# A change to a kernel

A Trainium2 kernel in Tile for eight cores. Each change is traced through the code before it is run; then its result is given, and at the end why.

## The inputs

From the reference program:

~~~python
kernel_name = 'mk_macaron_d1_jaxref_r8_7b8864'
_drawn_inputs = setup_float32
def setup_float32(seed: int=0):
    np.random.seed(seed)
    _w = jnp.asarray
    def _L0_attn_setup():
        import jax, jax.numpy as jnp
        import numpy as np
        B, S, E, H, G = (2, 256, 256, 16, 4)
        D = E // H
        key = jax.random.key(0)
        ks = jax.random.split(key, 7)
        scale = 1.0 / np.sqrt(E)
        x = jax.random.normal(ks[0], (B, S, E), dtype=jnp.float32)
        Wq = jax.random.normal(ks[1], (H, E, D), dtype=jnp.float32) * scale
        bq = jax.random.normal(ks[2], (H, D), dtype=jnp.float32) * 0.02
        Wk = jax.random.normal(ks[3], (G, E, D), dtype=jnp.float32) * scale
        bk = jax.random.normal(ks[4], (G, D), dtype=jnp.float32) * 0.02
        Wv = jax.random.normal(ks[5], (G, E, D), dtype=jnp.float32) * scale
        bv = jax.random.normal(ks[6], (G, D), dtype=jnp.float32) * 0.02
        return {'x': x, 'Wq': Wq, 'bq': bq, 'Wk': Wk, 'bk': bk, 'Wv': Wv, 'bv': bv}
    _L0_attn_in = _L0_attn_setup()
    def _L0_ffn_setup():
        import jax, jax.numpy as jnp
        import numpy as np
        H, I, E = (256, 512, 8)
        B, S = (2, 256)
        key = jax.random.key(0)
        ks = jax.random.split(key, 5)
        scale = 0.02
        return {'hidden_states': jax.random.normal(ks[0], (B, S, H), dtype=jnp.float32), 'router_w': jax.random.normal(ks[1], (H, E), dtype=jnp.float32) * scale, 'gate_w': jax.random.normal(ks[2], (E, H, I), dtype=jnp.float32) * scale, 'up_w': jax.random.normal(ks[3], (E, H, I), dtype=jnp.float32) * scale, 'down_w': jax.random.normal(ks[4], (E, I, H), dtype=jnp.float32) * scale}
    _L0_ffn_in = _L0_ffn_setup()
    _d = {'L0_attn_x': _L0_attn_in['x'], 'L0_attn_Wq': _L0_attn_in['Wq'], 'L0_attn_bq': _L0_attn_in['bq'], 'L0_attn_Wk': _L0_attn_in['Wk'], 'L0_attn_bk': _L0_attn_in['bk'], 'L0_attn_Wv': _L0_attn_in['Wv'], 'L0_attn_bv': _L0_attn_in['bv'], 'L0_ffn_router_w': _L0_ffn_in['router_w'], 'L0_ffn_gate_w': _L0_ffn_in['gate_w'], 'L0_ffn_up_w': _L0_ffn_in['up_w'], 'L0_ffn_down_w': _L0_ffn_in['down_w']}
    _x0 = _d['L0_attn_x']
    _d['L0_attn_x'] = jax.random.normal(jax.random.fold_in(jax.random.key(0), 1), (8, 256, 256), dtype=_x0.dtype)
    del _x0
    return _d
def setup_float32(seed=0):
    import zlib
    import numpy as np
    out = dict(_drawn_inputs(seed))
    spreads = {}
    factors = {'L0_attn_bq': 8.0,
     'L0_attn_bk': 8.0,
     'L0_ffn_router_w': 4.376,
     'L0_ffn_gate_w': 4.08,
     'L0_ffn_up_w': 4.045,
     'L0_ffn_down_w': 4.043}
    for name, (base, spread) in spreads.items():
        noise = np.random.default_rng([zlib.crc32(name.encode()), seed]).standard_normal(out[name].shape)
        drawn = base * np.exp(spread * noise) if base else spread * noise
        out[name] = jnp.asarray(drawn.astype(out[name].dtype))
    for name, factor in factors.items():
        out[name] = (out[name] * factor).astype(out[name].dtype)
    return out
def setup_inputs():
    return {k: jnp.asarray(v).astype(jnp.bfloat16) for k, v in setup_float32(0).items()}
~~~

## The kernel

This version passes the check below. Parts that the changes do not touch are left out, as marked.

~~~python
import concourse.bass as bass
from concourse import mybir
from concourse.libnrt import ArmIdentity, get_dma_mask_from_physical
from concourse.replica_groups import get_hbm_peer
F32 = mybir.dt.float32
F16 = mybir.dt.float16
BF = mybir.dt.bfloat16
U32 = mybir.dt.uint32
I32 = mybir.dt.int32
A = mybir.AluOpType
ACT = mybir.ActivationFunctionType
AX = mybir.AxisListType
E = mybir.EngineType
P = 128
CAP = 64
SCAP = 32
DEPTH = 4
NE = 8
def input_shard_spec():
    half = ("hbm", None, None)
    return {
        "L0_attn_x": (("core_a", "core_b", "hbm"), None, None),
        "L0_ffn_gate_w": half,
        "L0_ffn_up_w": half,
        "L0_ffn_down_w": half,
    }
def kernel(tc, ins, outs):
# ... lines 28 to 32 left out
    ) as pp:
        def pa(dt=F32, n=512, name="pa"):
            return pp.tile([P, n], dt, name=name, tag="pa", bufs=4)
        def pl(k, name="pl"):
            return pp.tile([P, 512], F32, name=name, tag=f"pl{k}", bufs=1)
        x0 = wp.tile([P, 2, 256], BF, name="x0")
        nc.sync.dma_start(out=x0[:], in_=x_d[0].rearrange("(t p) h -> p t h", p=P))
        rwb = wp.tile([P, 2, NE], BF, name="rwb")
        nc.scalar.dma_start(out=rwb[:], in_=ins["L0_ffn_router_w"].rearrange("(p j) e -> p j e", j=2))
        gate = [wp.tile([P, 4, 2, 512], BF, name=f"gate{k}") for k in range(2)]
        up = [wp.tile([P, 4, 2, 512], BF, name=f"up{k}") for k in range(2)]
        down = [wp.tile([P, 4, 4, 256], BF, name=f"down{k}") for k in range(2)]
        sync_dep = mybir.DependencyInfo(mybir.DependencyClass.Sync, mybir.DependencyReason.DATA)
        loads = []
        def load(out, in_):
            d = nc.sync.dma_start(out=out, in_=in_)
            if len(loads) >= DEPTH:
                tc.add_manual_dep(d.ins, loads[-DEPTH].ins.name, sync_dep, reason="pace")
            loads.append(d)
# ... lines 52 to 55 left out
        wqc = wp.tile([P, 16, 2, 16], BF, name="wqc")
        wkc = wp.tile([P, 4, 2, 16], BF, name="wkc")
        wv = wp.tile([P, 4, 2, 16], BF, name="wv")
# ... lines 59 to 61 left out
        bq4 = wp.tile([P, 4, 32], BF, name="bq4")
        bvr = wp.tile([P, 64], BF, name="bvr")
        onesf = wp.tile([P, P], F32, name="onesf")
        nc.vector.memset(onesf[:], 1.0)
        zer = wp.tile([P, 512], F16, name="zer")
        nc.vector.memset(zer[:], 0.0)
        mones = wp.tile([P, P], BF, name="mones")
        nc.vector.memset(mones[:], -1.0 / 256.0)
        ones16 = wp.tile([P, 256], F16, name="ones16")
        nc.vector.memset(ones16[:], 1.0)
        big16 = wp.tile([P, P], F16, name="big16")
        nc.gpsimd.memset(big16[:], 64.0)
        mhalf = wp.tile([P, 1], F32, name="mhalf")
        nc.gpsimd.memset(mhalf[:], -0.5)
        two16 = wp.tile([P, P], F16, name="two16")
        nc.gpsimd.memset(two16[:], 2.0)
        mean16 = wp.tile([P, P], F16, name="mean16")
        nc.gpsimd.memset(mean16[:], 1.0 / 128.0)
        epst = wp.tile([P, 1], F32, name="epst")
        nc.vector.memset(epst[:], 1e-5)
        def diag(dt, name):
            t = wp.tile([P, P], dt, name=name)
            nc.gpsimd.affine_select(
                out=t[:], in_=onesf[:], pattern=[[-1, P]], compare_op=A.is_equal, fill=0.0, base=0, channel_multiplier=1
            )
            return t
        idb = diag(BF, "idb")
        tri = wp.tile([P, P], F16, name="tri")
# ... lines 90 to 92 left out
        iota8 = wp.tile([P, NE], F32, name="iota8")
# ... lines 94 to 96 left out
        off8 = wp.tile([P, NE], F16, name="off8")
# ... lines 98 to 100 left out
        iota_l = wp.tile([P, 12, CAP], F16, name="iota_l")
        for lo, n in ((0, 8), (8, 4)):
# ... lines 103 to 111 left out
        iota = wp.tile([P, NE, CAP], F16, name="iota")
# ... lines 113 to 115 left out
        keep = wp.tile([P, 4, P], F16, name="keep")
# ... lines 117 to 121 left out
        tsel = wp.tile([P, 4, P], F16, name="tsel")
# ... lines 123 to 130 left out
        wq = wp.tile([P, 2, 4, 4, 32], BF, name="wq")
        wk = wp.tile([P, 2, 4, 32], BF, name="wk")
        nc.gpsimd.memset(wq[:], 0.0)
        nc.gpsimd.memset(wk[:], 0.0)
        kbd = wp.tile([P, 4, 256], F16, name="kbd")
        nc.gpsimd.memset(kbd[:], 0.0)
        vau = wp.tile([P, 2, 4, 17], F16, name="vau")
        nc.gpsimd.memset(vau[:], 1.0)
        def pad_attention_weights():
            for j in range(2):
                nc.gpsimd.tensor_copy(
                    out=wq[:, j, :, :, 0:16], in_=wqc[:].rearrange("p (g t) j d -> p j t g d", t=4)[:, j]
                )
                nc.gpsimd.tensor_copy(out=wk[:, j, :, 0:16], in_=wkc[:, :, j])
        rwf = wp.tile([P, 2, NE], F32, name="rwf")
        rwh = wp.tile([P, 2, NE], BF, name="rwh")
        rwl = wp.tile([P, 2, NE], BF, name="rwl")
        def prepare_router():
            ncs_ps = pa(name="ncs_ps")
            for j in range(2):
                nc.tensor.matmul(ncs_ps[:, 0:NE], lhsT=mones[:], rhs=rwb[:, j], start=j == 0, stop=j == 1)
            nc.vector.tensor_tensor(
                out=rwf[:], in0=rwb[:], in1=ncs_ps[:, 0:NE].unsqueeze(1).to_broadcast([P, 2, NE]), op=A.add
            )
            nc.vector.tensor_copy(out=rwh[:], in_=rwf[:])
            nc.vector.tensor_tensor(out=rwl[:], in0=rwf[:], in1=rwh[:], op=A.subtract)
        class Norm:
            def __init__(self, tag=""):
                self.st = sp.tile([P, 2, 6], F32, name=tag + "st")
                self.mv = sp.tile([P, 2, 2], F32, name=tag + "mv")
                self.lnv = sp.tile([P, 2], F32, name=tag + "lnv")
                self.rstd = sp.tile([P, 2], F32, name=tag + "rstd")
                self.xn = sp.tile([P, 2, 256], F16, name=tag + "xn")
            def bn(self, x, t):
                nc.vector.bn_stats(out=self.st[:, t], in_=x[:, t])
            def aggr(self, t):
                nc.vector.bn_aggr(out=self.mv[:, t], in_=self.st[:, t])
            def stats(self, x, t):
                self.bn(x, t)
                self.aggr(t)
            def scale(self, lo, hi):
                nc.scalar.activation(out=self.lnv[:, lo:hi], in_=self.mv[:, lo:hi, 1], func=ACT.Ln, bias=epst[:])
                nc.scalar.activation(out=self.rstd[:, lo:hi], in_=self.lnv[:, lo:hi], func=ACT.Exp, scale=-0.5)
            def scale_pool(self, t):
                vpe = sp.tile([P, 1], F32, name="vpe")
                nc.gpsimd.tensor_scalar(
                    out=vpe[:], in0=self.mv[:, t, 1:2], scalar1=1e-5, scalar2=None, op0=A.add
                )
                nc.gpsimd.tensor_tensor(out=self.rstd[:, t : t + 1], in0=vpe[:], in1=mhalf[:], op=A.pow)
            def on_pool(self, x, t):
                nc.gpsimd.tensor_scalar(
                    out=self.xn[:, t], in0=x[:, t], scalar1=self.mv[:, t, 0:1], scalar2=self.rstd[:, t : t + 1],
                    op0=A.subtract, op1=A.mult,
                )
            def on_dve(self, x, t):
                nc.vector.tensor_scalar(
                    out=self.xn[:, t], in0=x[:, t], scalar1=self.mv[:, t, 0:1], scalar2=self.rstd[:, t : t + 1],
                    op0=A.subtract, op1=A.mult,
                )
        def warm(wm, n, cols=512):
            for _ in range(n):
                nc.tensor.matmul(wm[:, 0:cols], lhsT=zer[:, 0:P], rhs=zer[:, 0:cols], start=True, stop=True)
        class Route:
            def __init__(self, x, xdt, ident, rws, nrm, split=False, tag=""):
                self.x, self.xdt, self.ident, self.rws, self.nrm, self.split = x, xdt, ident, rws, nrm, split
                self.cap = SCAP if split else CAP
                self.xT = sp.tile([P, 2, 2, P], xdt, name=tag + "xT")
                self.m8 = sp.tile([P, 2, 8], F32, name=tag + "m8")
                self.ix = sp.tile([P, 2, 8], U32, name=tag + "ix")
                self.oh = sp.tile([P, 2, NE], F16, name=tag + "oh")
                self.cj = sp.tile([P, 2, NE], F32, name=tag + "cj")
                self.code = sp.tile([P, 2], F32, name=tag + "code")
                self.disp = sp.tile([P, 2 + split, NE, self.cap], F16, name=tag + f"disp{self.cap}")
                self.dT = sp.tile([P, 2 + split, NE * self.cap // P, P], F16, name=tag + f"dT{self.cap}")
                self.over = sp.tile([P, NE], F16, name=tag + "over")
                self.lg, self.cd = {}, {}
            def room(self, lo, hi, ps=None):
                n = hi - lo
                ps = ps or pa(name="rt_ps")
                self.lg[lo] = ps[:, 0 : n * NE].rearrange("p (t e) -> p t e", t=n)
                self.cd[lo] = ps[:, 256 : 256 + n * NE].rearrange("p (t e) -> p t e", t=n)
            def transpose(self, t, ps, on_act):
                v = ps[:].bitcast(self.xdt)[:, 0:256].rearrange("p (j n) -> p j n", j=2)
                for j in range(2):
                    nc.tensor.transpose(v[:, j], self.x[:, t, bass.ds(j, P, step=2)], self.ident[:])
                if on_act:
                    nc.scalar.copy(out=self.xT[:, t], in_=v)
                else:
                    nc.vector.tensor_copy(out=self.xT[:, t], in_=v)
            def logits(self, lo, hi):
                terms = [(j, rw) for j in range(2) for rw in self.rws]
                for t in range(lo, hi):
                    for i, (j, rw) in enumerate(terms):
                        nc.tensor.matmul(
                            self.lg[lo][:, t - lo], lhsT=self.xT[:, t, j], rhs=rw[:, j], start=i == 0,
                            stop=i == len(terms) - 1,
                        )
            def pick(self, lo, hi):
                for t in range(lo, hi):
                    nc.vector.max(out=self.m8[:, t], in_=self.lg[lo][:, t - lo])
                for t in range(lo, hi):
                    nc.vector.max_index(out=self.ix[:, t], in_max=self.m8[:, t], in_values=self.lg[lo][:, t - lo])
                nc.vector.tensor_tensor(
                    out=self.oh[:, lo:hi], in0=iota8[:].unsqueeze(1).to_broadcast([P, hi - lo, NE]),
                    in1=self.ix[:, lo:hi, 0:1].to_broadcast([P, hi - lo, NE]), op=A.is_equal,
                )
            def rank(self, lo, hi):
                for t in range(lo, hi):
                    cd = self.cd[lo][:, t - lo]
                    nc.tensor.matmul(cd, lhsT=ones16[:, 0:P], rhs=off8[:], start=True, stop=False)
                    if t and self.split:
                        nc.tensor.matmul(cd, lhsT=mean16[:], rhs=self.over[:], start=False, stop=False)
                    elif t:
                        nc.tensor.matmul(cd, lhsT=ones16[:, 0:P], rhs=self.oh[:, 0], start=False, stop=False)
                    nc.tensor.matmul(cd, lhsT=tri[:], rhs=self.oh[:, t], start=False, stop=True)
            def codes(self, lo, hi):
                nc.vector.tensor_tensor(out=self.cj[:, lo:hi], in0=self.cd[lo], in1=self.oh[:, lo:hi], op=A.mult)
                nc.vector.tensor_reduce(out=self.code[:, lo:hi], in_=self.cj[:, lo:hi], axis=AX.X, op=A.add)
            def spill(self, ps):
                nc.tensor.matmul(ps[:, 0:NE], lhsT=ones16[:, 0:P], rhs=self.oh[:, 0], start=True, stop=True)
                nc.vector.tensor_scalar(
                    out=self.over[:], in0=ps[:, 0:NE], scalar1=float(-SCAP), scalar2=0.0, op0=A.add, op1=A.max
                )
            def spilled(self, eng):
                eng.tensor_scalar(
                    out=self.code[:, 0:1], in0=self.code[:, 0:1], scalar1=float(-SCAP), scalar2=None, op0=A.add
                )
                self.dispatch(2, 0, NE, 0, eng)
            def dispatch(self, k, lo, hi, t=None, eng=None):
                t = k if t is None else t
                (eng or nc.vector).tensor_scalar(
                    out=self.disp[:, k, lo:hi], in0=iota[:, lo:hi, 0 : self.cap], scalar1=self.code[:, t : t + 1],
                    scalar2=None, op0=A.is_equal,
                )
            def slots(self, hf, dst, act):
                ex = slice(hf * 4, hf * 4 + 4)
                ps = [pl(2 * hf + j, name=f"xs_ps{j}") for j in range(2)]
# ... lines 268 to 278 left out
            def slots_of(self, k, t, ps, start, stop):
                for j in range(2):
                    nc.tensor.matmul(
                        ps[j], lhsT=self.nrm.xn[:, t, bass.ds(j, P, step=2)], rhs=self.disp[:, k], start=start, stop=stop
                    )
            def back(self, t, on_act, ps=None):
                ps = ps or pa(F16, 1024, name="dT_ps")
                n = NE * self.cap // P
                d = self.disp[:, t].rearrange("p e c -> p (e c)")
                v = ps[:, 0 : n * P].rearrange("p (k n) -> p k n", k=n)
                for k in range(n):
                    nc.tensor.transpose(v[:, k], d[:, k * P : (k + 1) * P], id16[:])
                if on_act:
                    nc.scalar.copy(out=self.dT[:, t], in_=v)
                else:
                    nc.vector.tensor_copy(out=self.dT[:, t], in_=v)
            def prob(self):
                mlg = sp.tile([P, 2], F32, name="mlg")
                nc.vector.tensor_tensor(out=mlg[:], in0=self.m8[:, :, 0], in1=self.nrm.rstd[:], op=A.mult)
                th = sp.tile([P, 2], F32, name="th")
                nc.scalar.activation(out=th[:], in_=mlg[:], func=ACT.Tanh, scale=0.5)
                self.sc = sp.tile([P, 2], F32, name="sc")
                nc.vector.tensor_scalar(out=self.sc[:], in0=th[:], scalar1=1.0, scalar2=0.25, op0=A.add, op1=A.mult)
        def gate_up(i, src, col):
# ... lines 303 to 311 left out
            sg = sp.tile([P, 4, CAP], F32, name="sg", bufs=3)
            nc.scalar.activation(out=sg[:], in_=gu[:, 0], func=ACT.Silu)
            h = sp.tile([P, 4, CAP], F16, name="h", bufs=8)
            nc.vector.tensor_tensor(out=h[:], in0=sg[:], in1=gu[:, 1], op=A.mult)
            return h
        def ffn_down(k, dst, on_act, pairs):
            y_ps = pl(k, name=f"y_ps{k}")
            for c in range(4):
                for r, i, h in pairs:
                    nc.tensor.matmul(
                        y_ps[CAP * r : CAP * (r + 1), 0:256], lhsT=h[:, c], rhs=down[i // 4][:, i % 4, c], start=c == 0,
                        stop=c == 3,
                    )
            if on_act:
                nc.scalar.copy(out=dst[:], in_=y_ps[:, 0:256])
            else:
                nc.vector.tensor_copy(out=dst[:], in_=y_ps[:, 0:256])
        def gate_up2(i, src, ps=None):
            ps = ps or pa(name="gu_ps")
            gu = ps[:].rearrange("p (k e m c) -> p k e m c", k=2, e=2, m=4)
            for e in range(2):
                for k, w in ((0, gate), (1, up)):
                    for m in range(4):
                        for j in range(2):
                            nc.tensor.matmul(
                                gu[:, k, e, m], lhsT=w[(i + e) // 4][:, (i + e) % 4, j, m * P : (m + 1) * P],
                                rhs=src[:, j, (i + e) * SCAP : (i + e + 1) * SCAP], start=j == 0, stop=j == 1,
                            )
            sg = sp.tile([P, 2, 4, SCAP], F32, name="sg2", bufs=3)
            nc.scalar.activation(
                out=sg[:].rearrange("p e m c -> p (e m c)"), in_=ps[:, 0:256], func=ACT.Silu
            )
            h = sp.tile([P, 2, 4, SCAP], F16, name="h2", bufs=8)
            nc.vector.tensor_tensor(
                out=h[:].rearrange("p e m c -> p (e m c)"), in0=sg[:].rearrange("p e m c -> p (e m c)"),
                in1=ps[:, 256:512], op=A.mult,
            )
            return h
        def down2(b, hs, ps, dst, on_act):
            for c in range(4):
                for r in range(4):
                    nc.tensor.matmul(
                        ps[SCAP * r : SCAP * (r + 1), 0:256], lhsT=hs[r // 2][:, r % 2, c], rhs=down[b][:, r, c],
                        start=c == 0, stop=c == 3,
                    )
            if on_act:
                nc.scalar.copy(out=dst[:], in_=ps[:, 0:256])
            else:
                nc.vector.tensor_copy(out=dst[:], in_=ps[:, 0:256])
        def unpermute2(rt, parts, ps):
            terms = [(d, k, ys[k]) for d, ys in parts for k in range(2)]
            for n, (d, k, y) in enumerate(terms):
                nc.tensor.matmul(
                    ps[:, 0:256], lhsT=rt.dT[:, d, k], rhs=y[:], start=n == 0, stop=n == len(terms) - 1
                )
        def evacuate(dst, ps, act=(0, 1)):
            for j in range(2):
                if j in act:
                    nc.scalar.copy(out=dst[:, j], in_=ps[j])
                else:
                    nc.vector.tensor_copy(out=dst[:, j], in_=ps[j])
        def unpermute(rt, slots, first, o_ps=None):
            o_ps = o_ps or [pa(name="o_ps") for t in range(2)]
            for k, y in enumerate(slots, first):
                for t in range(2):
                    nc.tensor.matmul(o_ps[t][:, 0:256], lhsT=rt.dT[:, t, k], rhs=y[:], start=k == 0, stop=k == 3)
            return o_ps
        def combine(rt, o_ps, xo, t):
            nc.vector.scalar_tensor_tensor(
                out=xo[:, t], in0=o_ps[t][:, 0:256], scalar=rt.sc[:, t : t + 1], in1=rt.x[:, t], op0=A.mult, op1=A.add
            )
        def first_ffn(x, xo):
# ... lines 384 to 404 left out
            xs = [sp.tile([P, 2, 256], F16, name=f"xs{hf}") for hf in range(2)]
# ... lines 406 to 413 left out
            ys = [sp.tile([P, 256], F16, name=f"ys{k}") for k in range(4)]
# ... lines 415 to 440 left out
        class Wide:
            def __init__(self):
                self.rz = [wp.tile([P, 16], F32, name=f"rz{t}") for t in range(2)]
                self.bad = wp.tile([P, 2, 16], F16, name="bad")
                self.most = wp.tile([1, 3], I32, name="most")
            def sums(self, t):
                c = sp.tile([P, 16], F32, name="rzc")
                nc.gpsimd.tensor_scalar(
                    out=c[:], in0=self.rz[t][:], scalar1=1.0 / 60000.0, scalar2=512.0, op0=A.max, op1=A.min
                )
                d = sp.tile([P, 16], F32, name="rzd")
                nc.gpsimd.tensor_tensor(out=d[:], in0=c[:], in1=self.rz[t][:], op=A.subtract)
                nc.gpsimd.tensor_scalar(out=self.bad[:, t], in0=d[:], scalar1=0.0, scalar2=0.0, op0=A.is_equal, op1=A.is_equal)
            def count(self, ps, rt1, rt2):
                for t in range(2):
                    nc.tensor.matmul(ps[:, 0:NE], lhsT=ones16[:, 0:P], rhs=rt1.oh[:, t], start=t == 0, stop=t == 1)
# ... lines 457 to 469 left out
            def load(self, k):
                return nc.values_load(self.most[0:1, k : k + 1], min_val=0, max_val=16384)
        def more_slots(rt, xo, rounds):
            with tc.For_i(0, rounds, 1):
                nc.vector.tensor_scalar(out=rt.code[:], in0=rt.code[:], scalar1=float(-SCAP), scalar2=None, op0=A.add)
                xs = sp.tile([P, 2, 256], F16, name="mxs")
                ps = [pl(j, name="mxs_ps")[:, 0:256] for j in range(2)]
                for d in (2, 1):
                    rt.dispatch(d, 0, NE, d % 2)
                    rt.slots_of(d, d % 2, ps, d == 2, d == 1)
                    rt.back(d, True, pl(1 + d, name="mdT_ps")[:].bitcast(F16))
                evacuate(xs, ps)
                ys = []
                for b in range(2):
                    hs = [gate_up2(4 * b + 2 * k, xs, pl(k, name="mgu")) for k in range(2)]
                    y = sp.tile([P, 256], F16, name="mys")
                    down2(b, hs, pl(2 + b, name="my_ps"), y, True)
                    ys.append(y)
                for d in (2, 1):
# ... lines 489 to 494 left out
        def wide_path(xs, xo):
            x = wp.tile([P, 2, 256], F32, name="wx")
            xnT = wp.tile([P, 2, 256], F16, name="wxnT")
            negm = wp.tile([P, P], F32, name="negm")
# ... lines 499 to 503 left out
            def norm():
                nrm = Norm("w")
                for t in range(2):
                    nrm.stats(x, t)
                nrm.scale(0, 2)
                for t in range(2):
                    nrm.on_dve(x, t)
                for t in range(2):
                    tp = pa(F16, 1024, name="tp")
                    tv = tp[:, 0:256].rearrange("p (j n) -> p j n", j=2)
                    for j in range(2):
                        nc.tensor.transpose(tv[:, j], nrm.xn[:, t, bass.ds(j, P, step=2)], id16[:])
                    nc.vector.tensor_copy(out=xnT[:, :, t * P : (t + 1) * P], in_=tv)
                return nrm
            def ffn(acc):
                rt = Route(x, F32, idf, (rwf,), norm(), tag="w")
                rt.room(0, 2)
                for t in range(2):
                    rt.transpose(t, pl(t, name="xT_ps"), True)
                rt.logits(0, 2)
                rt.pick(0, 2)
                rt.prob()
                oh = sp.tile([P, 2, 12], F32, name="ohw")
                for t in range(2):
                    for lo, n in ((0, 8), (8, 4)):
                        nc.vector.tensor_scalar(
                            out=oh[:, t, lo : lo + n], in0=rt.oh[:, t, 0:n], scalar1=rt.sc[:, t : t + 1], scalar2=None,
                            op0=A.mult,
                        )
                w = sp.tile([P, 2, NE], F32, name="ww")
                for t in range(2):
                    nc.gpsimd.tensor_copy(out=w[:, t], in_=oh[:, t, bass.ds(nc.gpsimd.snap((pid_pool % 2) * 4), NE)])
                if acc is not x:
                    nc.vector.tensor_copy(out=acc[:], in_=x[:])
                for hf in range(2):
                    with tc.For_i(0, 4, 1) as i:
                        h = sp.tile([P, 4, 256], F16, name="wh")
                        for m in range(4):
                            gu = [pl(k, name="wgu") for k in range(2)]
                            for k, ww in enumerate((gate[hf], up[hf])):
                                for j in range(2):
                                    nc.tensor.matmul(
                                        gu[k][:, 0:256], lhsT=ww[:, bass.ds(i, 1), j, m * P : (m + 1) * P],
                                        rhs=xnT[:, j], start=j == 0, stop=j == 1,
                                    )
                            sg = sp.tile([P, 256], F32, name="wsg")
                            nc.scalar.activation(out=sg[:], in_=gu[0][:, 0:256], func=ACT.Silu)
                            nc.vector.tensor_tensor(out=h[:, m], in0=sg[:], in1=gu[1][:, 0:256], op=A.mult)
                        for t in range(2):
                            y = pl(2 + t, name="wy")
                            for c in range(4):
                                nc.tensor.matmul(
                                    y[:, 0:256], lhsT=h[:, c, t * P : (t + 1) * P], rhs=down[hf][:, bass.ds(i, 1), c],
                                    start=c == 0, stop=c == 3,
                                )
                            nc.vector.scalar_tensor_tensor(
                                out=acc[:, t], in0=y[:, 0:256], scalar=w[:, t, bass.ds(i + 4 * hf, 1)], in1=acc[:, t],
                                op0=A.mult, op1=A.add,
                            )
            def attention():
                norm()
                with tc.For_i(0, 4, 1) as g:
# ... lines 566 to 570 left out
                    for n in range(2):
                        dst = kv[:, 256 + 16 * n : 272 + 16 * n]
                        nc.tensor.matmul(dst, lhsT=ones16[:, 0:P], rhs=bvr[:, bass.ds(g * 16, 16)], start=True, stop=False)
                        for j in range(2):
                            nc.tensor.matmul(
                                dst, lhsT=xnT[:, j, n * P : (n + 1) * P], rhs=wv[:, bass.ds(g, 1), j], start=False, stop=j == 1
                            )
                    kT = sp.tile([16, 256], F32, name="wkT")
                    nc.vector.tensor_copy(out=kT[:], in_=kv[0:16, 0:256])
                    v = sp.tile([P, 2, 16], F16, name="wvv")
                    nc.vector.tensor_copy(out=v[:], in_=kv[:, 256:288].rearrange("p (n d) -> p n d", n=2))
                    for t in range(4):
                        q_ps = pl(0, name="wq_ps")
                        for n in range(2):
                            dst = q_ps[0:16, n * P : (n + 1) * P]
                            nc.tensor.matmul(dst, lhsT=bq4[:, bass.ds(g, 1), 0:16], rhs=tsel[:, t], start=True, stop=False)
                            for j in range(2):
# ... lines 588 to 591 left out
                        qT = sp.tile([16, 256], F32, name="wqT")
                        nc.vector.tensor_copy(out=qT[:], in_=q_ps[0:16, 0:256])
                        for n in range(2):
# ... lines 595 to 599 left out
                            s = sp.tile([P, 256], F32, name="wsc")
# ... lines 601 to 605 left out
                            nm = sp.tile([P, 2], F32, name="wnm")
                            nc.vector.tensor_reduce(out=nm[:, 0:1], in_=s[:, 0:keys], axis=AX.X, op=A.max)
                            nc.vector.tensor_scalar(
                                out=nm[:, 1:2], in0=nm[:, 0:1], scalar1=-0.25, scalar2=None, op0=A.mult
                            )
                            pr = sp.tile([P, 256], F16, name="wpr")
                            z = sp.tile([P, 2], F32, name="wz")
# ... lines 613 to 620 left out
                            pT = sp.tile([P, 256], F16, name="wpT")
# ... lines 622 to 632 left out
            ffn(x)
            attention()
            ffn(x)
            nc.vector.tensor_copy(out=xo[:], in_=x[:])
        def middle(rt1, o_ps, x, xo, rt2):
# ... lines 638 to 642 left out
            xnT = sp.tile([P, 2, 256], F16, name="xnT")
            qT = sp.tile([P, 2, 4, P], F16, name="qT")
            kT = sp.tile([P, 2, P], F16, name="kT")
            tv = {}
            def biases(n):
                nc.tensor.matmul(
                    qv[n], lhsT=bq4[:].rearrange("p g d -> p (g d)"), rhs=tsel[:], start=True, stop=False
                )
            def turn(t):
                tp = pa(F16, 1024, name="tp")
                tv[t] = tp[:, 0:256].rearrange("p (j n) -> p j n", j=2)
                for j in range(2):
                    nc.tensor.transpose(tv[t][:, j], nrm.xn[:, t, bass.ds(j, P, step=2)], id16[:])
            def turned(t):
                nc.scalar.copy(out=xnT[:, :, t * P : (t + 1) * P], in_=tv[t])
# ... lines 658 to 674 left out
            def k_block(g, n):
                nc.vector.tensor_copy(
                    out=kbd[32 * g : 32 * g + 32, g, n * P : (n + 1) * P], in_=kT[32 * g : 32 * g + 32, n]
                )
            def keys(n):
                nc.vector.tensor_copy(out=kT[:, n], in_=kv[n][0])
                k_block(0, n)
            def values(n):
                nc.vector.tensor_copy(out=vau[:, n, :, 0:16], in_=kv[n][1])
                for g in range(1, 4):
                    k_block(g, n)
# ... lines 686 to 690 left out
            def score(g, kt, qt):
                sps[g, kt, qt] = s = pa(name="s")
                nc.tensor.matmul(
                    s[:], lhsT=kbd[:, g, kt * P : (kt + 1) * P], rhs=qT[:, qt].rearrange("p t n -> p (t n)"), start=True,
                    stop=True,
                )
            def soften(g, kt, qt):
                p = sp.tile([P, 4, P], F16, name="p", bufs=6)
                nc.scalar.activation(
                    out=p[:].rearrange("p t n -> p (t n)"), in_=sps[g, kt, qt][:], func=ACT.Exp, scale=0.25
                )
                return p
            def causal(p):
                nc.vector.tensor_tensor(out=p[:], in0=p[:], in1=keep[:], op=A.mult)
            rz = wide.rz
            tmp = [sp.tile([P, 16, 16], F32, name=f"tmp{t}") for t in range(2)]
            def finish(t, src, lo, hi):
                ov = src.rearrange("p (h d) -> p h d", d=17)
                c = slice(lo * 16, hi * 16)
                nc.vector.reciprocal(out=rz[t][:, lo:hi], in_=ov[:, :, 16])
                nc.vector.tensor_tensor(
                    out=tmp[t][:, lo:hi], in0=ov[:, :, 0:16], in1=rz[t][:, lo:hi].unsqueeze(2).to_broadcast([P, hi - lo, 16]),
                    op=A.mult,
                )
                nc.vector.tensor_tensor(
                    out=xo[:, t, c], in0=tmp[t][:, lo:hi].rearrange("p h d -> p (h d)"), in1=x[:, t, c], op=A.add
                )
            biases(0)
            biases(1)
            warm(wm, 4)
            combine(rt1, o_ps, x, 0)
            nrm.stats(x, 0)
# ... lines 723 to 741 left out
            def attend0(g):
                for t in range(4):
                    nc.tensor.matmul(pvv[0][:, g, t], lhsT=p[g][:, t], rhs=vau[:, 0, g], start=True, stop=True)
# ... lines 745 to 766 left out
            finish(0, pv[0][:, 0:272], 0, 16)
            wide.sums(0)
            def attend1(g):
                dst = lastv if g == 3 else pvv[1][:, g]
                for t in range(4):
                    nc.tensor.matmul(dst[:, t], lhsT=pc[g][:, t], rhs=vau[:, 1, g], start=True, stop=False)
                    nc.tensor.matmul(dst[:, t], lhsT=pb[g][:, t], rhs=vau[:, 0, g], start=False, stop=True)
            for g in range(1, 4):
                pc[g] = soften(g, 1, 1)
                causal(pc[g])
                if g == 3:
                    rt2.pick(0, 1)
# ... lines 779 to 790 left out
                if g == 2:
                    rt2.room(0, 1, pl(1, name="rt_ps"))
                    rt2.logits(0, 1)
                    wm = pl(0, name="wm")
                    warm(wm, 1)
            nc.scalar.preload_act_table_set("silu_and_others")
            finish(1, pv[1][:, 0:204], 0, 12)
            attend1(3)
            rt2.rank(0, 1)
            rt2.spill(pl(0, name="spill"))
            finish(1, last, 12, 16)
            wide.sums(1)
        def second_ffn(rt1, rt):
            nrm, x = rt.nrm, rt.x
            xs = [sp.tile([P, 2, 256], F16, name=f"xs{t}") for t in range(2)]
            ys = [[sp.tile([P, 256], F16, name=f"ys{t}{b}") for b in range(2)] for t in range(2)]
            hs = [[], []]
            o_ps = {}
            def gu(t, k):
                hs[t].append(gate_up2(2 * k, xs[t]))
            def dn(t, b, on_act):
                down2(b, hs[t][2 * b : 2 * b + 2], pl(2 * t + b, name="y_ps"), ys[t][b], on_act)
            def un(t, parts):
                o_ps[t] = pa(name="o_ps")
                unpermute2(rt, parts, o_ps[t])
            rt.transpose(1, pl(0, name="xT_ps"), True)
            rt.codes(0, 1)
            rt.dispatch(0, 0, NE)
            nrm.stats(x, 1)
            nrm.scale_pool(1)
            nrm.on_pool(x, 1)
            rt.spilled(nc.gpsimd)
            ps = pa(name="xs_ps")
            ps = [ps[:, j * 256 : (j + 1) * 256] for j in range(2)]
            rt.slots_of(0, 0, ps, True, True)
            evacuate(xs[0], ps)
            rt.room(1, 2)
            rt.logits(1, 2)
            rt.back(0, True)
            gu(0, 0)
            rt.pick(1, 2)
            rt.rank(1, 2)
            rt.codes(1, 2)
            rt.dispatch(1, 0, NE)
            gu(0, 1)
            ps = [pl(2 + j, name="xs_ps")[:, 0:256] for j in range(2)]
            rt.slots_of(2, 0, ps, True, False)
            rt.slots_of(1, 1, ps, False, True)
            evacuate(xs[1], ps, (0,))
            gu(0, 2)
            rt.back(2, True)
            rt.back(1, True)
            gu(0, 3)
            rt.prob()
            wide.count(pl(3, name="cnt_ps"), rt1, rt)
            dn(0, 0, True)
            gu(1, 0)
            dn(0, 1, True)
            gu(1, 1)
            gu(1, 2)
            gu(1, 3)
            dn(1, 0, True)
            most = wide.load(0)
            dn(1, 1, False)
            un(0, [(0, ys[0]), (2, ys[1])])
            un(1, [(1, ys[1])])
            return most, o_ps
        wide = Wide()
        x1 = wp.tile([P, 2, 256], F32, name="x1")
        x2 = wp.tile([P, 2, 256], F32, name="x2")
        x3 = wp.tile([P, 2, 256], BF, name="x3")
        xr = wp.tile([P, 2, 256], F16, name="xr")
        yr = [wp.tile([P, 256], F16, name=f"yr{i}") for i in range(2)]
        ev = [wp.tile([P, 8, 256], BF, name=f"ev{t}") for t in range(2)]
# ... lines 865 to 868 left out
            def to_peer(*moves):
                for arm in tc.SwitchCoreId([E.Pool], n=128):
                    peer = get_hbm_peer(arm.pa)
                    for dst, src, sem in moves:
                        cc.remote_dma(
                            dst, src, remote_sem=sem, pid=peer.peer_pid, routing_id=peer.peer_routing_id,
                            dma_engine_mask=peer.peer_dma_mask,
                        )
# ... lines 877 to 920 left out
~~~

## The check

Each version is built for the chip and then run in the instruction-level simulator with its race detector on. The run must end, and the outputs must be finite and agree with the reference within bounds. A version can fail by a data race, a semaphore race, a deadlock, NaN or inf, wrong values, a read of memory that it has not written, or a refusal by the build. The simulator fills memory that was never written with NaN and refuses most reads of bytes that still belong to an earlier tile. Tile gives a tile its slot at its first write; tiles of one tag take their slots in the order in which the code first writes them, while other ready work may be reordered; a deadlock over slots is found when the kernel is built.

## Change 1, to the kernel above

~~~diff
--- before.py
+++ after.py
@@ -226,14 +226,20 @@
                             stop=i == len(terms) - 1,
                         )
             def pick(self, lo, hi):
+                for _ in self.picking(lo, hi):
+                    pass
+            def picking(self, lo, hi):
                 for t in range(lo, hi):
                     nc.vector.max(out=self.m8[:, t], in_=self.lg[lo][:, t - lo])
+                yield
                 for t in range(lo, hi):
                     nc.vector.max_index(out=self.ix[:, t], in_max=self.m8[:, t], in_values=self.lg[lo][:, t - lo])
+                yield
                 nc.vector.tensor_tensor(
                     out=self.oh[:, lo:hi], in0=iota8[:].unsqueeze(1).to_broadcast([P, hi - lo, NE]),
                     in1=self.ix[:, lo:hi, 0:1].to_broadcast([P, hi - lo, NE]), op=A.is_equal,
                 )
+                yield
             def rank(self, lo, hi):
                 for t in range(lo, hi):
                     cd = self.cd[lo][:, t - lo]
@@ -251,14 +257,14 @@
                 nc.vector.tensor_scalar(
                     out=self.over[:], in0=ps[:, 0:NE], scalar1=float(-SCAP), scalar2=0.0, op0=A.add, op1=A.max
                 )
-            def spilled(self, eng):
-                eng.tensor_scalar(
+            def spilled(self):
+                nc.vector.tensor_scalar(
                     out=self.code[:, 0:1], in0=self.code[:, 0:1], scalar1=float(-SCAP), scalar2=None, op0=A.add
                 )
-                self.dispatch(2, 0, NE, 0, eng)
-            def dispatch(self, k, lo, hi, t=None, eng=None):
+                self.dispatch(2, 0, NE, 0)
+            def dispatch(self, k, lo, hi, t=None):
                 t = k if t is None else t
-                (eng or nc.vector).tensor_scalar(
+                nc.vector.tensor_scalar(
                     out=self.disp[:, k, lo:hi], in0=iota[:, lo:hi, 0 : self.cap], scalar1=self.code[:, t : t + 1],
                     scalar2=None, op0=A.is_equal,
                 )
@@ -341,6 +347,8 @@
             nc.scalar.activation(
                 out=sg[:].rearrange("p e m c -> p (e m c)"), in_=ps[:, 0:256], func=ACT.Silu
             )
+            return sg, ps
+        def product2(sg, ps):
             h = sp.tile([P, 2, 4, SCAP], F16, name="h2", bufs=8)
             nc.vector.tensor_tensor(
                 out=h[:].rearrange("p e m c -> p (e m c)"), in0=sg[:].rearrange("p e m c -> p (e m c)"),
@@ -481,7 +489,7 @@
                 evacuate(xs, ps)
                 ys = []
                 for b in range(2):
-                    hs = [gate_up2(4 * b + 2 * k, xs, pl(k, name="mgu")) for k in range(2)]
+                    hs = [product2(*gate_up2(4 * b + 2 * k, xs, pl(k, name="mgu"))) for k in range(2)]
                     y = sp.tile([P, 256], F16, name="mys")
                     down2(b, hs, pl(2 + b, name="my_ps"), y, True)
                     ys.append(y)
@@ -507,15 +515,15 @@
                     nrm.stats(x, t)
                 nrm.scale(0, 2)
                 for t in range(2):
-                    nrm.on_dve(x, t)
+                    nrm.on_pool(x, t)
                 for t in range(2):
                     tp = pa(F16, 1024, name="tp")
                     tv = tp[:, 0:256].rearrange("p (j n) -> p j n", j=2)
                     for j in range(2):
                         nc.tensor.transpose(tv[:, j], nrm.xn[:, t, bass.ds(j, P, step=2)], id16[:])
-                    nc.vector.tensor_copy(out=xnT[:, :, t * P : (t + 1) * P], in_=tv)
+                    nc.scalar.copy(out=xnT[:, :, t * P : (t + 1) * P], in_=tv)
                 return nrm
-            def ffn(acc):
+            def ffn():
                 rt = Route(x, F32, idf, (rwf,), norm(), tag="w")
                 rt.room(0, 2)
                 for t in range(2):
@@ -526,29 +534,31 @@
                 oh = sp.tile([P, 2, 12], F32, name="ohw")
                 for t in range(2):
                     for lo, n in ((0, 8), (8, 4)):
-                        nc.vector.tensor_scalar(
+                        nc.gpsimd.tensor_scalar(
                             out=oh[:, t, lo : lo + n], in0=rt.oh[:, t, 0:n], scalar1=rt.sc[:, t : t + 1], scalar2=None,
                             op0=A.mult,
                         )
                 w = sp.tile([P, 2, NE], F32, name="ww")
                 for t in range(2):
                     nc.gpsimd.tensor_copy(out=w[:, t], in_=oh[:, t, bass.ds(nc.gpsimd.snap((pid_pool % 2) * 4), NE)])
-                if acc is not x:
-                    nc.vector.tensor_copy(out=acc[:], in_=x[:])
                 for hf in range(2):
                     with tc.For_i(0, 4, 1) as i:
                         h = sp.tile([P, 4, 256], F16, name="wh")
-                        for m in range(4):
+                        for m in range(0, 4, 2):
                             gu = [pl(k, name="wgu") for k in range(2)]
                             for k, ww in enumerate((gate[hf], up[hf])):
-                                for j in range(2):
-                                    nc.tensor.matmul(
-                                        gu[k][:, 0:256], lhsT=ww[:, bass.ds(i, 1), j, m * P : (m + 1) * P],
-                                        rhs=xnT[:, j], start=j == 0, stop=j == 1,
-                                    )
-                            sg = sp.tile([P, 256], F32, name="wsg")
-                            nc.scalar.activation(out=sg[:], in_=gu[0][:, 0:256], func=ACT.Silu)
-                            nc.vector.tensor_tensor(out=h[:, m], in0=sg[:], in1=gu[1][:, 0:256], op=A.mult)
+                                for n in range(2):
+                                    for j in range(2):
+                                        nc.tensor.matmul(
+                                            gu[k][:, n * 256 : (n + 1) * 256],
+                                            lhsT=ww[:, bass.ds(i, 1), j, (m + n) * P : (m + n + 1) * P],
+                                            rhs=xnT[:, j], start=j == 0, stop=j == 1,
+                                        )
+                            sg = sp.tile([P, 512], F32, name="wsg")
+                            nc.scalar.activation(out=sg[:], in_=gu[0][:], func=ACT.Silu)
+                            nc.vector.tensor_tensor(
+                                out=h[:, m : m + 2].rearrange("p m n -> p (m n)"), in0=sg[:], in1=gu[1][:], op=A.mult
+                            )
                         for t in range(2):
                             y = pl(2 + t, name="wy")
                             for c in range(4):
@@ -557,7 +567,7 @@
                                     start=c == 0, stop=c == 3,
                                 )
                             nc.vector.scalar_tensor_tensor(
-                                out=acc[:, t], in0=y[:, 0:256], scalar=w[:, t, bass.ds(i + 4 * hf, 1)], in1=acc[:, t],
+                                out=x[:, t], in0=y[:, 0:256], scalar=w[:, t, bass.ds(i + 4 * hf, 1)], in1=x[:, t],
                                 op0=A.mult, op1=A.add,
                             )
             def attention():
@@ -576,21 +586,23 @@
                                 dst, lhsT=xnT[:, j, n * P : (n + 1) * P], rhs=wv[:, bass.ds(g, 1), j], start=False, stop=j == 1
                             )
                     kT = sp.tile([16, 256], F32, name="wkT")
-                    nc.vector.tensor_copy(out=kT[:], in_=kv[0:16, 0:256])
+                    nc.scalar.copy(out=kT[:], in_=kv[0:16, 0:256])
                     v = sp.tile([P, 2, 16], F16, name="wvv")
-                    nc.vector.tensor_copy(out=v[:], in_=kv[:, 256:288].rearrange("p (n d) -> p n d", n=2))
-                    for t in range(4):
+                    nc.scalar.copy(out=v[:], in_=kv[:, 256:288].rearrange("p (n d) -> p n d", n=2))
+                    with tc.For_i(0, 4, 1) as t:
                         q_ps = pl(0, name="wq_ps")
                         for n in range(2):
                             dst = q_ps[0:16, n * P : (n + 1) * P]
-                            nc.tensor.matmul(dst, lhsT=bq4[:, bass.ds(g, 1), 0:16], rhs=tsel[:, t], start=True, stop=False)
+                            nc.tensor.matmul(
+                                dst, lhsT=bq4[:, bass.ds(g, 1), 0:16], rhs=tsel[:, bass.ds(t, 1)], start=True, stop=False
+                            )
                             for j in range(2):
                                 nc.tensor.matmul(
                                     dst, lhsT=wqc[:, bass.ds(g * 4 + t, 1), j], rhs=xnT[:, j, n * P : (n + 1) * P],
                                     start=False, stop=j == 1,
                                 )
                         qT = sp.tile([16, 256], F32, name="wqT")
-                        nc.vector.tensor_copy(out=qT[:], in_=q_ps[0:16, 0:256])
+                        nc.scalar.copy(out=qT[:], in_=q_ps[0:16, 0:256])
                         for n in range(2):
                             keys = (n + 1) * P
                             s_ps = pl(1, name="ws")
@@ -605,7 +617,7 @@
                             )
                             nm = sp.tile([P, 2], F32, name="wnm")
                             nc.vector.tensor_reduce(out=nm[:, 0:1], in_=s[:, 0:keys], axis=AX.X, op=A.max)
-                            nc.vector.tensor_scalar(
+                            nc.gpsimd.tensor_scalar(
                                 out=nm[:, 1:2], in0=nm[:, 0:1], scalar1=-0.25, scalar2=None, op0=A.mult
                             )
                             pr = sp.tile([P, 256], F16, name="wpr")
@@ -630,9 +642,10 @@
                                 out=x[:, n, cols], in0=o_ps[:, 0:16], scalar=z[:, 1:2], in1=x[:, n, cols], op0=A.mult,
                                 op1=A.add,
                             )
-            ffn(x)
-            attention()
-            ffn(x)
+            with tc.For_i(0, 2, 1) as layer:
+                ffn()
+                with tc.If(layer == 0):
+                    attention()
             nc.vector.tensor_copy(out=xo[:], in_=x[:])
         def middle(rt1, o_ps, x, xo, rt2):
             nrm, nrm2 = Norm(), rt2.nrm
@@ -708,13 +721,16 @@
                 ov = src.rearrange("p (h d) -> p h d", d=17)
                 c = slice(lo * 16, hi * 16)
                 nc.vector.reciprocal(out=rz[t][:, lo:hi], in_=ov[:, :, 16])
+                yield
                 nc.vector.tensor_tensor(
                     out=tmp[t][:, lo:hi], in0=ov[:, :, 0:16], in1=rz[t][:, lo:hi].unsqueeze(2).to_broadcast([P, hi - lo, 16]),
                     op=A.mult,
                 )
+                yield
                 nc.vector.tensor_tensor(
                     out=xo[:, t, c], in0=tmp[t][:, lo:hi].rearrange("p h d -> p (h d)"), in1=x[:, t, c], op=A.add
                 )
+                yield
             biases(0)
             biases(1)
             warm(wm, 4)
@@ -764,7 +780,8 @@
             attend0(2)
             score(1, 0, 1)
             attend0(3)
-            finish(0, pv[0][:, 0:272], 0, 16)
+            for _ in finish(0, pv[0][:, 0:272], 0, 16):
+                pass
             wide.sums(0)
             def attend1(g):
                 dst = lastv if g == 3 else pvv[1][:, g]
@@ -774,8 +791,6 @@
             for g in range(1, 4):
                 pc[g] = soften(g, 1, 1)
                 causal(pc[g])
-                if g == 3:
-                    rt2.pick(0, 1)
                 if g < 3:
                     score(g + 1, 1, 1)
                 attend1(g - 1)
@@ -794,20 +809,25 @@
                     wm = pl(0, name="wm")
                     warm(wm, 1)
             nc.scalar.preload_act_table_set("silu_and_others")
-            finish(1, pv[1][:, 0:204], 0, 12)
             attend1(3)
+            fa, fb, pick = finish(1, pv[1][:, 0:204], 0, 12), finish(1, last, 12, 16), rt2.picking(0, 1)
+            for step in (fa, pick, fa, fb, pick, fa, fb, pick, fb):
+                next(step)
+            warm(wm, 4)
             rt2.rank(0, 1)
             rt2.spill(pl(0, name="spill"))
-            finish(1, last, 12, 16)
-            wide.sums(1)
         def second_ffn(rt1, rt):
             nrm, x = rt.nrm, rt.x
             xs = [sp.tile([P, 2, 256], F16, name=f"xs{t}") for t in range(2)]
             ys = [[sp.tile([P, 256], F16, name=f"ys{t}{b}") for b in range(2)] for t in range(2)]
             hs = [[], []]
             o_ps = {}
-            def gu(t, k):
+            def gu(t, k, whole=True):
                 hs[t].append(gate_up2(2 * k, xs[t]))
+                if whole:
+                    multiply(t, k)
+            def multiply(t, k):
+                hs[t][k] = product2(*hs[t][k])
             def dn(t, b, on_act):
                 down2(b, hs[t][2 * b : 2 * b + 2], pl(2 * t + b, name="y_ps"), ys[t][b], on_act)
             def un(t, parts):
@@ -818,8 +838,9 @@
             rt.dispatch(0, 0, NE)
             nrm.stats(x, 1)
             nrm.scale_pool(1)
-            nrm.on_pool(x, 1)
-            rt.spilled(nc.gpsimd)
+            wide.sums(1)
+            wm = pl(1, name="wm")
+            warm(wm, 1)
             ps = pa(name="xs_ps")
             ps = [ps[:, j * 256 : (j + 1) * 256] for j in range(2)]
             rt.slots_of(0, 0, ps, True, True)
@@ -827,11 +848,14 @@
             rt.room(1, 2)
             rt.logits(1, 2)
             rt.back(0, True)
-            gu(0, 0)
             rt.pick(1, 2)
+            gu(0, 0, False)
             rt.rank(1, 2)
+            rt.spilled()
             rt.codes(1, 2)
+            nrm.on_dve(x, 1)
             rt.dispatch(1, 0, NE)
+            multiply(0, 0)
             gu(0, 1)
             ps = [pl(2 + j, name="xs_ps")[:, 0:256] for j in range(2)]
             rt.slots_of(2, 0, ps, True, False)
~~~

### Trace

1. Hunks in order.
 - `pick` becomes a wrapper over the generator `picking`, which has three yields.
 - `spilled` and `dispatch` lose `eng` and always use the Vector engine (buffers `code`, `disp`).
 - `gate_up2` returns `sg, ps`; the new `product2` makes `h2`. `more_slots` composes the two.
 - Wide `norm` moves to `on_pool` and `nc.scalar.copy`. Wide `ffn` loses `acc`, moves the `ohw` scaling to GpSimd, and computes two `m` blocks per pass (`wsg` 256 to 512 columns, whole banks pl0 and pl1).
 - Wide attention: ScalarE copies, `For_i` over `t`, `tsel[:, bass.ds(t, 1)]`, `nm` on GpSimd. The three calls become a `For_i` over `layer` with `tc.If(layer == 0)`.
 - `finish` becomes a generator; the row-1 tail of `middle` is interleaved with `picking`, with a `warm(wm, 4)` on pl0.
 - `second_ffn`: `sums(1)` moves in, a `warm` on pl1 is added, `on_pool` becomes a later `on_dve`, `spilled()` comes later, and `gu(0, 0, False)` is split from `multiply(0, 0)`.

2. Do the generators run every statement? `for step in (fa, pick, fa, fb, pick, fa, fb, pick, fb)` names each generator three times. The first `next` runs to the first yield, so three calls execute all three statements and stop at the third yield; no StopIteration is raised. The resulting order is recip a, max, mult a, recip b, max_index, add a, mult b, is_equal, add b. Every consumer follows its producer. `finish(0, ...)` is drained by `for _ in finish(...)`. The printed `finish` calls cover row 0 heads 0-16 and row 1 heads 0-12 and 12-16, so all output columns are produced; an extra call in left-out lines would be idle, but no head remains for one.

3. Does `pick` still precede its readers? `rt2.rank(0, 1)` for `t = 0` reads `self.oh[:, 0]`, and `spill` reads it too; both come after the loop. `lg[0]` lies in `pl(1, name="rt_ps")`, written at `g == 2`. The next printed pl1 tile is the `wm` of `second_ffn`, so the logits are intact at the later pick.

4. `attend1(3)` now comes before the read of `pv[1][:, 0:204]`. Could its output overwrite that range? For `g == 3` it goes to `lastv`, not `pvv[1][:, 3]`, while `finish(1, last, 12, 16)` reads `last`. Where `last` is allocated is left out. It cannot be pl0: the old code wrote `spill(pl(0))` before reading `last`, which with `bufs=1` could not have passed. Sharing with `pv[1]` is not shown by any line and is not assumed.

5. `warm(wm, 4)` keeps the pl0 tile alive longer. `wm = pl(0, name="wm")` is made at `g == 2` after `rt2.logits(0, 1)`. The next printed pl0 tile is `spill`, first written after this warm, so order of first writes and last accesses agrees. The left-out middle lines of trip `g == 3` are not guessed at. No code reads `wm`, and a start=True write of zeros changes only its own bank.

6. New `wm = pl(1)` in `second_ffn`: does a reader of the old pl1 tile remain? `rt.codes(0, 1)` reads `cd[0]`, in columns 256 to 263 of that bank, and stands earlier in the text. After it nothing printed uses `lg[0]` or `cd[0]`; `room(1, 2)` makes entry 1 in a `pa` tile. The warm therefore waits for `codes` and closes. The next pl1 tile is `y_ps` of `dn(0, 1)`, much later.

7. Slots around the split product. `pa` first writes run `xs_ps`, `rt_ps`, `dT_ps`, `gu_ps` for (0,0): four tiles for four slots. `multiply(0, 0)` reads the fourth before `gu(0, 1)` asks for a fifth, which takes the slot of `xs_ps`, read by `evacuate(xs[0], ps)`. The sixth takes `rt_ps`, last read by `codes(1, 2)`, which also precedes it. Does anything between `gu(0, 0, False)` and `multiply` need a fresh `pa`? `rank`, `spilled`, `codes`, `on_dve` and `dispatch` allocate none. `sg2` has 3 slots with one held; `h2` has 8, and exactly 4 + 4 are made here.

8. Types of `hs`: `gu` appends a pair, and `multiply(t, k)` replaces index k. Trips (0,0), (0,1), (0,2), (0,3) and (1,0) to (1,3) each append at index k, so `hs[t][k]` is right, and `dn(0, 0)` takes two finished `h` tiles. In `more_slots`, `product2(*gate_up2(...))` unpacks the pair; pl0 and pl1 are each read before the next `b`.

9. `spilled()` later: `dispatch(0)` has read `code[:, 0:1]` before 32 is subtracted. `codes(1, 2)` writes column 1 only. `slots_of(2, ...)` and `back(2)` come after `disp[:, 2]`. `more_slots` starts from the same value as before.

10. `on_dve(x, 1)` comes after `scale_pool(1)` wrote `rstd[:, 1:2]` and before `slots_of(1, 1, ...)` reads `xn[:, 1]`. Does anything read `xn[:, 1]` sooner? `transpose(1)` uses `self.x`, and `slots_of(0, 0)` and `slots_of(2, 0)` use row 0. It closes. `wide.sums(1)` reads `rz[1]`, complete after the third `fb` step (its reciprocal is the first), and writes `bad[:, 1]` before `wide.count`.

11. Wide `ffn`: at m = 0 and 2, the groups n = 0 (columns 0-255) and n = 1 (256-511) share a bank. Does the second start destroy the first? The Trainium skill's PSUM page says a first matmul clears written bits over the bank, not data; group 0 is finished after j = 1, so its sums remain. `h[:, m : m + 2]` flattens to 512 columns, matching `sg` and `gu[1]`. One instruction's output stays at 256 columns. `wsg` grows by 1 KiB per buffer; the whole total cannot be formed.

12. Engine legality: the GpSimd operands `oh`, `rt.oh`, `rt.sc`, `nm`, `x` and `xn` are SBUF tiles; the PSUM reads that moved (`tv`, `kv`, `q_ps`) went to ScalarE, which the skill's PSUM page allows. The matmul operand `tsel[:, bass.ds(t, 1)]` is [128, 1, 128], the same form as the existing `down[hf][:, bass.ds(i, 1), c]`. `bass.ds(g * 4 + t, 1)` runs 0 to 15 over the 16 of `wqc`.

13. Layer loop: trip 0 runs ffn then attention; trip 1 runs ffn and skips attention, so the sequence is preserved. `x` is carried in one wp tile; `xnT` is rewritten by `norm` before each use. `layer == 0` as a runtime condition is a form no other printed line uses; whether the value type supports it is builder behaviour not shown. Left-out lines using `t` (such as the one setting `cols`) are not guessed at.

14. Weighing: no printed line yields a fault. Remaining risks are the build of the `If` and nested loops in the wide path, and pl0's extended life. The riskiest new access is the pl1 `warm` over the route tile, closed by `rt.codes(0, 1)` standing before it. The forecast is a pass, with a build refusal next.

Verdict before the run: it passes the check (chance of passing: 79 in 100).

### Result

The version deadlocked.

~~~text
concourse.bass_interp.DeadlockException: Deadlock detected!
Tile tp_3509 (needed by I-3484, BassTileLoopBlock from kernel.py::645) is waiting for a slot of tag 'pa' of pool 'ps' (bufs=4); only 2 of that tag's slots are held (by o_ps_3192, o_ps_3197), but this control-flow block can't start until as many are free as its body uses.
If the tiles on a line above must be live at the same time, raise bufs= for their tag or give some of them another tag.
Core 0, ins I-3767, InstTensorCopy from kernel.py::649 deadlocked waiting for instruction I-3608, InstTensorScalarPtr from kernel.py::569 to complete in instruction I-3767
Core 0, ins I-3767, InstTensorCopy from kernel.py::649 deadlocked waiting for instruction I-3745, InstTensorScalarPtr from kernel.py::641 to complete in instruction I-3767
Core 0, ins I-3767, InstTensorCopy from kernel.py::649 deadlocked waiting for instruction I-3602, InstTensorScalarPtr from kernel.py::569 to complete in instruction I-3767
Core 0, ins I-3767, InstTensorCopy from kernel.py::649 deadlocked waiting for instruction I-3766, InstTensorScalarPtr from kernel.py::641 to complete in instruction I-3767
Core 0, ins I-3767, InstTensorCopy from kernel.py::649 deadlocked waiting for instruction I-3484, BassTileLoopBlock from kernel.py::645 to start in instruction I-3767
Core 0, ins I-3768, InstMemset from kernel.py::921 deadlocked waiting for instruction I-3767, InstTensorCopy from kernel.py::649 to start in instruction I-3768
Core 0, ins I-3769, InstMemset from kernel.py::923 deadlocked waiting for instruction I-3768, InstMemset from kernel.py::921 to start in instruction I-3769
Core 0, ins I-3770, InstMemset from kernels/tile_own_5d03d
~~~

## Trying a fix

The message says that the layer loop, `I-3484` at line 645, cannot start: tag `pa` has 4 slots, `o_ps_3192` and `o_ps_3197` hold 2, and the body uses more than the 2 left. These are the tiles of `un(0, ...)` and `un(1, ...)`; their readers are left out and likely follow the wide path. Counted from the code, `norm` makes two `tp` tiles and `rt.room(0, 2)` one `rt_ps`, so one `ffn` already asks for 3, and `attention` repeats `norm`. As straight code each tile could wait for its own slot; `tc.For_i(0, 2, 1)` makes them one demand at the start. The later lines only follow; the last is cut. A repair must take the body off `pa`. Both helpers move to `pl` banks, since more `pa` buffers would exceed the eight PSUM banks.

~~~diff
--- before.py
+++ after.py
@@ -518,5 +518,5 @@
                     nrm.on_pool(x, t)
                 for t in range(2):
-                    tp = pa(F16, 1024, name="tp")
+                    tp = pl(t, name="tp")[:].bitcast(F16)
                     tv = tp[:, 0:256].rearrange("p (j n) -> p j n", j=2)
                     for j in range(2):
@@ -526,5 +526,5 @@
             def ffn():
                 rt = Route(x, F32, idf, (rwf,), norm(), tag="w")
-                rt.room(0, 2)
+                rt.room(0, 2, pl(2, name="rt_ps"))
                 for t in range(2):
                     rt.transpose(t, pl(t, name="xT_ps"), True)
~~~

No printed tile of the layer body then uses `pa`, so the two held `o_ps` slots no longer matter. On pl0 and pl1, `tp` is copied out before `xT_ps`; on pl2, `rt_ps` is read by `pick` before `wy`. No bank or space is added, and the bitcast matches `mdT_ps`. Left-out attention tiles may still use `pa`, and the nested loops or the `If` may hide a second fault. A pass is more likely than not. Chance of passing: 73 in 100.

The patched version passed the check.

The run confirms that taking three printed `pa` requests of `ffn`, and the two of `attention`, off the tag lets the layer loop start; the patched version was not run on a chip. It shows neither the body's exact slot count nor whether `rt.room` had to move as well. The try says that a repair must take the body off `pa`, which is too strict: by the message, a body that uses no more than the two free slots could start. The patch cures the fault for the check and keeps all of change 1. It gives up the four-slot tag for these tiles: `tp` now shares one-slot tags with `xT_ps` and `wgu`, and `rt_ps` shares one with `wy`.

## Why change 1 failed

The rule that decides the case comes from the message about the layer loop: this control-flow block can't start until as many slots of the tag are free as its body uses, while straight code asks tile by tile. In the kernel before change 1 the same `pa` lines stood outside any printed loop, so each tile could take a slot that an earlier one had released. The printed PSUM tiles of the inner loops came from `pl` tags. What encloses the call of `wide_path` is left out.

On a chip. The build stops while the instructions are being ordered, so no program exists and nothing reaches a chip.

The trace in hindsight. Step 13 went wrong. It checked that the layer loop preserves the sequence and carries `x`, but never counted the tiles that the new block allocates. Its doubt about `layer == 0` played no part: the message does not object to that condition, and the patched version passed with it.

Step 7 counted `pa` slots only up to the sixth tile of `second_ffn`. It did not follow the tag to `o_ps[t] = pa(name="o_ps")` and `return most, o_ps`, whose two tiles outlive `second_ffn`.

Step 7 also assigned particular old slots to the fifth and sixth tiles, treating allocation as strict rotation. The code does not show that; Tile fixes only the order of first writes.

Step 14 named the build of the `If` and the wide path's nested loops as a remaining risk, but gave no count of slots. Its statement that no printed line yields a fault was false, and so was its forecast of a pass.

To carry over. When straight-line Tile code is wrapped in a `For_i` or another control-flow block, count the slots of each tag that the whole body may use against `bufs` less the tiles that, like the two `o_ps` here, stay live across the block and are not used in its body. Tiles of one tag can share a slot inside the body, as `tp`, `xT_ps` and `wgu` on `pl(0)` do in the patched version with `bufs=1`, but by the message the block can't start until as many of the tag's slots are free as its body uses. Reuse that worked one tile at a time does not satisfy such a block while tiles that its body does not use, like the two `o_ps` here, hold slots of the tag that it needs.
